# A change to a kernel

A Trainium2 kernel in raw Bass. Each change is traced through the code before it is run; then its result is given, and at the end why.

## The inputs

From the reference program:

~~~python
kernel_name = 'mk_conv_preact_d4_conv_nchw48_r2_64373b'
~~~

The reference program's inputs, by name, type and shape:

~~~text
x: float32 [4, 48, 128, 128]
L0_conv_qkv_w: float32 [144, 48, 1, 1]
L0_conv_dw_w: float32 [144, 1, 3, 3]
L0_conv_proj_w: float32 [48, 48, 1, 1]
L0_conv_temperature: float32 [1, 1, 1]
L1_conv_down_w: float32 [48, 48, 5]
L1_conv_down_b: float32 [48]
L1_conv_right_w: float32 [48, 48, 5]
L1_conv_right_b: float32 [48]
L1_conv_left_w: float32 [48, 48, 5]
L1_conv_left_b: float32 [48]
L2_conv_down_w: float32 [48, 48, 5]
L2_conv_down_b: float32 [48]
L2_conv_right_w: float32 [48, 48, 5]
L2_conv_right_b: float32 [48]
L2_conv_left_w: float32 [48, 48, 5]
L2_conv_left_b: float32 [48]
L3_conv_W1: float32 [48, 16]
L3_conv_b1: float32 [16]
L3_conv_gamma: float32 [8]
L3_conv_beta: float32 [8]
L3_conv_dw_w: float32 [8, 1, 3, 3]
L3_conv_dw_b: float32 [8]
L3_conv_pw_w: float32 [8, 8, 1, 1]
L3_conv_pw_b: float32 [8]
L3_conv_W2: float32 [8, 48]
L3_conv_b2: float32 [48]
~~~

## The kernel

This version passes the check below. Parts that the changes do not touch are left out, as marked.

~~~python
from contextlib import ExitStack
import concourse.bass as bass
from concourse import mybir
ALU = mybir.AluOpType
ACT = mybir.ActivationFunctionType
AX = mybir.AxisListType.X
F32 = mybir.dt.float32
ds = bass.ds
NB, C, H, W = 4, 48, 128, 128
HALF = 64
P = HALF + C
LO, HI = slice(0, C), slice(HALF, P)
K2, J2 = H // 2, W // 2
SUB = K2 * J2
IMG = 2 * SUB
COLS = NB * IMG
BN = 512
NSTAT = IMG // BN
GN_EPS = 1e-5
NORM_FLOOR_SQ = 1e-24
IN_ROWS = 16
IN_COLS = IN_ROWS * W
LOADS = H // IN_ROWS
BLK = 8
NBLK = K2 // BLK
# ... lines 26 to 30 left out
CHUNK = 2048
NCH = COLS // CHUNK
PER = IMG // CHUNK
VCH = 2
V_COLS = 5120
TOK = 48
HID = 16
G = HID // 2
TCOLS = H * W * C // 128
TPAIRS = TCOLS // (2 * TOK)
GROUPS = TPAIRS // 4
GW = W + 2
WQ = 16
NQ = W // WQ
LN_EPS = 1e-5
TWO = 2
# ... lines 47 to 55 stand in the diff
N_BAND = G * 3 * 5
ATT_LINKS = 8
MLP_LINKS = 10
EARLY = 10
class Chain:
    def __init__(self, eng, sem):
        self.eng, self.sem, self.links, self.turn = eng, sem, 0, None
    def enter(self, turn, rate):
        self.turn, self.rate, self.first = turn, rate, self.links
    def leave(self, turns):
        assert self.links == self.first + self.rate, (self.links - self.first, self.rate)
        self.links, self.turn = self.first + turns * self.rate, None
    def link(self, ins):
        ins.then_inc(self.sem, 1)
        self.links += 1
        self.eng.wait_ge(self.sem, self.links if self.turn is None else self.turn * self.rate + self.links)
def build(nc, x, qkv_t, v_w, dw_t, dw_v, proj_t, temp, scan_w, scan_b,
          w1, b1, gamma, beta, gdw, gdw_b, gpw_t, gpw_b, w2, b2,
          ident_c, group_half_c, group_flat_c, saved, flat, out):
    with ExitStack() as ctx:
        def sb(name, shape):
            return ctx.enter_context(nc.sbuf_tensor(name, shape, F32))
        def sem(name):
            return ctx.enter_context(nc.semaphore(name))
# ... lines 80 to 86 stand in the diff
        gn_off = sb("gn_off", [128, NB])
        gn_sq = sb("gn_sq", [128, NB])
        gn_var = sb("gn_var", [128, NB])
        gn_std = sb("gn_std", [128, NB])
        gn_scale = sb("gn_scale", [128, NB])
        gn_shift = sb("gn_shift", [128, NB])
        live_row = sb("live_row", [P, 1])
# ... lines 94 to 100 stand in the diff
        image_n = image[0:P, :].rearrange("p (g n b) -> p g b n", g=2, b=2)
        def cut(at, dims, parts=128):
            n = 1
            for m in dims:
                n *= m
            v = work[0:parts, at:at + n]
            if len(dims) == 2:
                v = v.rearrange("p (a b) -> p a b", a=dims[0])
# ... lines 109 to 115 stand in the diff
        at = 8 * ZSUB
        qkv_sb = cut(at, [3 * C], P)
        at += 3 * C
        qk_w = [cut(at + i * 6 * QK, [3, 2, QK], P) for i in range(2)]
# ... lines 120 to 134 left out
        ones = cut(at + 6 * C, [C], QK)
        at += 7 * C
        dwv_sb, temp_sb, col = cut(at, [9], C), cut(at + 9, [1], C), cut(at + 10, [8], QK)
        at += 18
        zero_row = cut(at, [J2], P)
# ... lines 140 to 173 stand in the diff
        bank_gram, bank_small, bank_wt = bank[2], bank[3], bank[4]
        bank_out = bank[5:7]
        bank_gn = bank[7]
# ... lines 177 to 179 left out
        s_gate_zero = sem("s_gate_zero")
# ... lines 181 to 187 left out
        s_stat = sem("s_stat")
        s_dve = sem("s_dve")
        s_gn_v = sem("s_gn_v")
        s_gn_mm = sem("s_gn_mm")
        s_gn_std = sem("s_gn_std")
        s_gn = sem("s_gn")
# ... lines 194 to 212 left out
        s_tail = sem("s_tail")
        s_back = [sem(f"s_back{i}") for i in range(PER)]
        s_kept_v = sem("s_kept_v")
# ... lines 216 to 223 stand in the diff
        s_xt_p = sem("s_xt_p")
        s_xt_a = sem("s_xt_a")
        s_xt_v = sem("s_xt_v")
        s_hid = sem("s_hid")
        s_gelu = sem("s_gelu")
        s_hid_t = sem("s_hid_t")
        s_hid_a = sem("s_hid_a")
        s_hid_v = sem("s_hid_v")
# ... lines 232 to 238 left out
        s_add = sem("s_add")
        s_res3 = [sem(f"s_res3_{i}") for i in range(2)]
        s_b2 = sem("s_b2")
# ... lines 242 to 250 left out
        SCANS = [(True, False, 0, False), (False, False, 0, True), (True, True, 1, False), (False, True, 2, False)]
        def line(g, along_w, at):
            return image_l[:, g, at % 2, :, at // 2, :] if along_w else image_l[:, g, at % 2, at // 2, :, :]
# ... lines 254 to 264 stand in the diff
        TAPS = [(LO, 0, 0, 1), (LO, 1, 0, 0), (HI, 0, 0, 2), (HI, 1, 0, 1), (LO, 1, 1, 2), (HI, 0, 1, 0)]
        def conv_rows(sub):
            return [(0, 1, -1), (1, 0, 0), (2, 1, 0)] if sub == 0 else [(0, 0, 0), (1, 1, 0), (2, 0, 1)]
        @block.sync
        def _(sp):
            rows = x.rearrange("b c h w -> b c (h w)")
            sp.wait_ge(s_gap, 2)
            with sp.Fori(0, NB) as b:
                with sp.Fori(0, LOADS // 2) as q:
                    for m in range(2):
                        sp.wait_ge(s_split, b * LOADS + q * 2 + m + 1)
                        src = rows[ds(b, 1), :, ds(q * 2 * IN_COLS + m * IN_COLS, IN_COLS)]
                        sp.dma_start(rows_in[m][LO, :], src.rearrange("b c n -> (b c) n")).then_inc(s_load[m], 16)
# ... lines 278 to 287 left out
            for dst, src in gate_consts:
                sp.dma_start(dst, src).then_inc(s_gate_w, 16)
            sp.wait_ge(s_scan_w, 1)
# ... lines 291 to 305 left out
            sp.wait_ge(s_x1, TWO + 2 * 2 * NBLK)
            for half, rows in enumerate((LO, HI)):
                sp.dma_start(saved[0][half, :, 0:2 * IMG], image[rows, 0:2 * IMG]).then_inc(s_save[0], 16)
            for i in range(SAVES):
                sp.wait_ge(s_x1, TWO + (NB - 1) * 2 * NBLK + (i + 1) * 2 * NBLK // SAVES)
                for half, rows in enumerate((LO, HI)):
                    dst, src = (v.rearrange("p (s n) -> p s n", s=2)[:, :, i * IMG // SAVES:(i + 1) * IMG // SAVES]
                                for v in (saved[0][half, :, 2 * IMG:], image[rows, 2 * IMG:]))
                    sp.dma_start(dst, src).then_inc(s_save[1], 16)
            sp.wait_ge(s_save[0], 32)
            sp.wait_ge(s_save[1], 32 * SAVES)
            sp.wait_ge(s_back_gap, KEPT)
            def bring(c):
                for half, rows in enumerate((LO, HI)):
                    sp.dma_start(back[c % PER][rows, :],
                                 saved[0][half, :, c * CHUNK:(c + 1) * CHUNK]).then_inc(s_back[c % PER], 16)
            def save_columns(b, c0, c1):
                for half, rows in enumerate((LO, HI)):
                    sp.dma_start(saved[1][half, :, b * IMG + c0:b * IMG + c1],
                                 image[rows, b * IMG + c0:b * IMG + c1]).then_inc(s_keep[b // 2], 16)
            for c in range(PER):
                bring(c)
            for b in range(NB - 1):
                for m in range(PER):
                    if m < VCH:
                        sp.wait_ge(s_kept_v, b * VCH + m + 1)
                    else:
                        sp.wait_ge(s_kept_p, b * (PER - VCH) + m - VCH + 1)
                    bring((b + 1) * PER + m)
                save_columns(b, 0, IMG)
            sp.wait_ge(s_kept_v, NB * VCH)
            save_columns(NB - 1, 0, VCH * CHUNK)
            sp.wait_ge(s_kept_p, NB * (PER - VCH))
            save_columns(NB - 1, VCH * CHUNK, IMG)
# ... lines 340 to 368 stand in the diff
                    sp.dma_start(grid_out[b][:, part, :],
                                 toks[:, b, :].rearrange("p (c w) -> p c w", c=C)[:, part, :]).then_inc(s_out, 16)
            sp.wait_ge(s_out, 32 * NB)
        @block.gpsimd
        def _(pool):
            pool_chain = Chain(pool, s_pool)
            def ms(v, value):
                pool_chain.link(nc.gpsimd.memset(v, value))
# ... lines 377 to 379 left out
            for m in range(2):
                nc.gpsimd.memset(rows_in[m][32:HALF, :], 0.0).then_inc(s_gap, 1)
# ... lines 382 to 400 left out
            for m in range(KEPT):
                nc.gpsimd.memset(kept[m][32:HALF, :], 0.0).then_inc(s_back_gap, 1)
            pool.wait_ge(s_back_gap, KEPT)
            pool.wait_ge(s_const, 16 * N_CONST)
            pool.wait_ge(s_gate_w, 16 * N_GATE)
            n = 0
            for c in range(G):
                for dx in range(3):
                    for dy in range(3):
                        tap = gdw_sb[:, c * 9 + dy * 3 + dx:c * 9 + dy * 3 + dx + 1]
                        if dy:
                            pool.wait_ge(s_band, n)
                            ins = nc.gpsimd.tensor_scalar(band_tmp[dy - 1], identp[:, dy:dy + 128], tap, None, ALU.mult)
                            ins.then_inc(s_band, 1)
                            pool.wait_ge(s_band, n + 1)
                            nc.gpsimd.tensor_tensor(band[:, c * 3 + dx, :], band[:, c * 3 + dx, :], band_tmp[dy - 1],
                                                    ALU.add).then_inc(s_band, 1)
                            n += 2
                        else:
                            nc.gpsimd.tensor_scalar(band[:, c * 3 + dx, :], identp[:, 0:128], tap, None,
                                                    ALU.mult).then_inc(s_band, 1)
                            n += 1
            assert n == N_BAND
            pool.wait_ge(s_band, N_BAND)
            pool.wait_ge(s_swap, 6 * K2 + 1)
            for g in range(2):
                pool.wait_ge(s_state[g], PASSES * STEPS + 1)
            with pool.Fori(0, NB) as b:
                for m in range(VCH, PER):
# ... lines 430 to 469 stand in the diff
                      (v_sb, v_w), (dwv_sb, dw_v), (proj_sb, proj_t), (temp_sb, temp.partition_broadcast(C))]
            assert len(consts) == N_CONST
            for dst, src in consts:
                act.dma_start(dst, src).then_inc(s_const, 16)
            def split(c):
                m, b, k0 = c % 2, c // LOADS, c % LOADS * BLK
                act.wait_ge(s_load[m], 32 * (c // 2 + 1))
                src = rows_in[m].rearrange("p (k s j q) -> p s k j q", k=BLK, s=2, j=J2)[:, :, :, :, 0]
# ... lines 478 to 486 stand in the diff
                    kk0, rows = 1 - sub, BLK + 1
                    top = isinstance(n, int) and n == 0 and sub == 1
                    bottom = isinstance(n, int) and n == NBLK - 1 and sub == 0
                    if top or bottom:
                        o = sub * ZSUB + (0 if top else BLK + 1) * J2
# ... lines 492 to 503 left out
            def norms(b):
                act.wait_ge(s_sm_v, 5 * b + 1)
                nc.scalar.activation(col[:, 2:3], col[:, 1:2], ACT.Sqrt).then_inc(s_sm_a, 1)
# ... lines 507 to 510 left out
            act.wait_ge(s_gn, 1)
# ... lines 512 to 519 left out
            act.wait_ge(s_gn, 2)
# ... lines 521 to 558 left out
            def normalise(layer, b, c0, c1):
                act.wait_ge(s_gn, 2 * layer + 3 + b // 2)
# ... lines 561 to 572 left out
            def exchange(along_w, i, n):
                def part(rows, s):
# ... lines 575 to 577 left out
                nc.scalar.copy(swap_tmp[HI], part(LO, 1)).then_inc(s_swap, 1)
                own_wait(act, s_swap, n + 2)
                nc.scalar.copy(part(LO, 1), part(HI, 0)).then_inc(s_swap, 1)
                own_wait(act, s_swap, n + 3)
                nc.scalar.copy(part(HI, 0), swap_tmp[HI]).then_inc(s_swap, 1)
            for layer in range(2):
# ... lines 584 to 608 left out
                with act.Fori(0, K2 - 1) as i:
                    for g in range(2):
                        own_wait(act, s_prod[g], 2 * i + (prod0 + 2))
                    exchange(True, K2 - 1 - i, 3 * i + n0)
# ... lines 613 to 631 stand in the diff
                    nc.scalar.activation(hid_t[:, i * 512:(i + 1) * 512], bank[2 + i][:, :], ACT.Gelu).then_inc(s_gelu, 1)
                act.wait_ge(s_gelu, b * 5 + 4)
                nc.scalar.activation(hid_t, hid_t, ACT.Gelu).then_inc(s_gelu, 1)
            def take_turned(b, first, dst):
                for i in range(2):
                    act.wait_ge(s_gt_p, b * 8 + (first + i))
                    nc.scalar.copy(dst[:, i * 512:(i + 1) * 512], bank[i][:, :]).then_inc(s_gt_a, 1)
            def mlp(b, more):
                for i in range(2):
                    act.wait_ge(s_hid_t, b * 4 + (i + 1))
                    nc.scalar.copy(*hidden_views(i)).then_inc(s_hid_a, 1)
                for g in range(0, 4 if more else 0, 2):
                    take_tokens(b + 1, g)
                act.wait_ge(s_ln, b * 2 + 1)
                nc.scalar.activation(s4, s3, ACT.Sqrt).then_inc(s_ln_a, 1)
                for g in range(4, EARLY if more else 0, 2):
                    take_tokens(b + 1, g)
                act.wait_ge(s_ln, b * 2 + 2)
                nc.scalar.copy(n_pad[:, :, 1:1 + W].rearrange("p c (q w) -> p q c w", q=NQ),
                               spm.rearrange("p (q c w) -> p q c w", q=NQ, c=G)).then_inc(s_ln_a, 1)
                take_turned(b, 1, n_t)
                for g in range(EARLY, GROUPS if more else 0, 2):
                    take_tokens(b + 1, g)
# ... lines 655 to 665 stand in the diff
        def _(pe):
            mm = nc.tensor.matmul
            def group_sums(r, parts, groups, c0=0, c1=NB, which=(0, 1)):
                for i in which:
                    pe.wait_ge(s_gn_v, 3 * r + 1 + i)
                    mm(bank_gn[0:parts, i * NB + c0:i * NB + c1], groups, (mean_var[:, :, 0], gn_sq[:, :])[i][0:parts, c0:c1],
                       start=True, stop=True).then_inc(s_gn_mm, 1)
            pe.wait_ge(s_const, 16 * N_CONST)
            group_sums(0, P, group_half[:, :], 0, 1)
            pe.wait_ge(s_wts, 1)
            def query_keys(stages, pairs, slots, gram_free, packed):
# ... lines 677 to 697 left out
                def gram_pair(i):
                    pe.wait_ge(s_qk_sb, pairs + (i + 1 + TWO))
# ... lines 700 to 713 left out
            def key_norms(b):
                own_wait(pe, s_sm_v, 5 * b + 2)
                mm(bank_small[0:C, 0:C], ones, gram_d[:, C:QK], start=True, stop=True).then_inc(s_sm_t, 1)
            def mixing(b):
                own_wait(pe, s_sm_v, 5 * b + 4)
                mm(bank_small[0:C, 64:64 + C], probs_n, proj_sb, start=True, stop=True).then_inc(s_sm_t, 1)
# ... lines 720 to 762 left out
            def step(layer, done, scan, n):
# ... lines 764 to 766 left out
                for g in range(2):
# ... lines 768 to 772 left out
                    mm(dst[:, 0:J2 - 1, :], wt[:, 2], src[:, 1:J2, :], start=False, stop=True).then_inc(s_prod[g], 1)
            for layer in range(2):
# ... lines 775 to 780 left out
                for scan in range(PASSES):
                    if scan == 2:
# ... lines 783 to 790 stand in the diff
                        pe.wait_ge((s_xt_a, s_xt_v)[g % 2], b * (GROUPS // 2) + g // 2)
# ... lines 792 to 798 stand in the diff
                    if after and g % 8 == 0:
                        pe.wait_ge((s_hid_a, s_hid_v)[g // 8], b * 2)
                    lanes = slice(g % 4 * 2 * HID, (g % 4 + 1) * 2 * HID)
                    last = mm(bank[2 + g // 4][lanes, :], w1_sb, x_t[g % 2][0:97, :], start=True, stop=True)
# ... lines 803 to 808 left out
            def mlp(b, more):
# ... lines 810 to 815 left out
                if more:
                    pe.wait_ge(s_xn, b + 2)
# ... lines 818 to 824 left out
                pe.wait_ge(s_add, b * 2 * NQ + TWO)
# ... lines 826 to 848 left out
                for f in range(2):
                    for q in range(NQ):
                        if q % 4 == 0 and f == 0:
                            pe.wait_ge(s_gt_a, b * 4 + (q // 4 + 3))
                        pe.wait_ge(s_add, b * 2 * NQ + (f * NQ + q + 1))
                        mm(bank[6 + q % 2][:, 0:TOK // 2 * WQ], g_t[:, q * 128:(q + 1) * 128],
                           w2_k[:, f * TOK // 2:(f + 1) * TOK // 2, :].rearrange("p a b -> p (a b)"),
                           start=True, stop=True).then_inc(s_proj, 1)
# ... lines 857 to 865 stand in the diff
            link = chain.link
            v = nc.vector
            stat6 = stats[:, :].rearrange("p (b n) -> p b n", b=NB)
            def take_stats(parts, b, c, src):
# ... lines 870 to 877 stand in the diff
                    last.then_inc(s_gn_v, 1)
                if 1 in which:
                    dve.wait_ge(s_gn_mm, 2 * r + 1)
                    link(v.tensor_copy(gn_mean[p, c], bank_gn[p, c]))
                    link(v.tensor_tensor(gn_off[p, c], mean_var[p, c, 0], gn_mean[p, c], ALU.subtract))
                    link(v.tensor_tensor(gn_sq[p, c], gn_off[p, c], gn_off[p, c], ALU.mult))
# ... lines 884 to 893 stand in the diff
                        v.tensor_scalar(gn_shift[p, c], gn_shift[p, c], one_row, None, ALU.add).then_inc(s_gn, 1)
                    else:
                        v.scalar_tensor_tensor(out=gn_shift[p, c], in0=gn_mean[p, c], scalar=-1.0, in1=gn_scale[p, c],
                                               op0=ALU.mult, op1=ALU.mult).then_inc(s_gn, 1)
                    dve.wait_ge(s_gn, r + 1)
            v.memset(bank_out[0][:, :], 0.0)
            v.memset(bank_out[1][:, :], 0.0)
            v.memset(gn_std[:, :], 1.0)
# ... lines 902 to 907 stand in the diff
                    v.tensor_tensor(qk_w[buf][rows, dy, pos, :], qkv_sb[rows, 0:QK], dw_sb[rows, dy * 3 + dx, 0:QK],
                                    ALU.mult)
            for side, dx in ((0, 0), (1, 2)):
                for dy, rows in enumerate((LO, HI)):
# ... lines 912 to 916 left out
            def x_stats(c):
                dve.wait_ge(s_split, c + 1 + TWO)
# ... lines 919 to 922 left out
                last.then_inc(s_stat, 1)
            for c in range(LOADS):
                x_stats(c)
            dve.wait_ge(s_stat, 1 + LOADS)
            group_norm(0, P, NSTAT, 0, 1)
            def take_pair(pairs, i):
                dve.wait_ge(s_qk, pairs + (i + 1 + 4))
                dve.wait_ge(s_gram, pairs + (i + 1))
                v.tensor_copy(qk_sb[i % 2], bank[i % 2][:, 0:4 * QK]).then_inc(s_qk_sb, 1)
            def softmax_step(b, t):
                if t == 0:
                    dve.wait_ge(s_gram, b * PAIRS + (PAIRS + TWO))
# ... lines 935 to 938 left out
                elif t == 1:
                    dve.wait_ge(s_sm_a, 2 * b + 1)
                    link(v.reciprocal(col[:, 3:4], col[:, 2:3]))
                    v.tensor_scalar(gram_d, ident[0:QK, 0:QK], col[:, 3:4], None, ALU.mult).then_inc(s_sm_v, 1)
                elif t == 2:
# ... lines 944 to 948 left out
                    v.tensor_scalar(col[0:C, 5:6], col[0:C, 4:5], -1.0, None, ALU.mult).then_inc(s_sm_v, 1)
                elif t == 3:
                    dve.wait_ge(s_sm_a, 2 * b + 2)
                    link(v.reciprocal(col[0:C, 7:8], col[0:C, 6:7]))
                    v.tensor_scalar(probs_n, probs, col[0:C, 7:8], None, ALU.mult).then_inc(s_sm_v, 1)
# ... lines 954 to 974 left out
            def add_block(b, n, staged, between=None):
                for sub in range(2):
# ... lines 977 to 980 left out
                    v.tensor_tensor(dst, dst, bank_out[sub][0:P, :], ALU.add).then_inc(s_x1, 1)
                    dve.wait_ge(s_x1, b * 2 * NBLK + 2 * n + (sub + 1 + TWO))
# ... lines 983 to 986 left out
            for i in range(PAIRS):
# ... lines 988 to 990 left out
                if i == PAIRS - 3:
                    dve.wait_ge(s_stat, X_STATS)
# ... lines 993 to 1003 left out
            for b in range(NB - 2):
# ... lines 1005 to 1008 left out
                add_block(b, NBLK - 1, None, lambda: pack(b * 2 * NBLK + 3 * NBLK, 0)).then_inc(s_stat, 1)
            take_all(NB - 2)
            dve.wait_ge(s_stat, X_STATS + 2)
            for n in range(NBLK):
# ... lines 1013 to 1016 left out
                if n == NBLK - 1:
                    last.then_inc(s_stat, 1)
# ... lines 1019 to 1026 left out
            last.then_inc(s_stat, 1)
            def step(layer, done, scan, n):
# ... lines 1029 to 1031 left out
                for g in range(2):
                    dve.wait_ge(s_prod[g], done + (layer * PASSES * STEPS + 1))
                    prod = bank[g][0:P, 0:2 * J2].rearrange("p (j b) -> p j b", b=2)
                    v.tensor_tensor(line(g, along_w, at), prod, line(g, along_w, src), ALU.add).then_inc(s_state[g], 1)
            for layer in range(2):
                if layer:
                    for pair in range(2):
                        for u in range(2 * pair, 2 * pair + 2):
                            for m in range(VCH):
                                dve.wait_ge(s_back[m], u * 32 + 32)
                                dst = image[0:P, u * IMG + m * CHUNK:u * IMG + (m + 1) * CHUNK]
                                v.tensor_tensor(dst, dst, back[m], ALU.add).then_inc(s_kept_v, 1)
                            for m in range(PER):
                                if m < VCH:
                                    dve.wait_ge(s_kept_v, VCH * u + (m + 1))
                                else:
                                    dve.wait_ge(s_kept_p, (PER - VCH) * u + (m - VCH + 1))
# ... lines 1049 to 1052 left out
                            last.then_inc(s_stat, 1)
                        if pair == 0:
                            dve.wait_ge(s_stat, X_STATS + NB + 2)
                            group_norm(4, P, NSTAT, 0, 2)
                dve.wait_ge(s_stat, X_STATS + (1 + layer) * NB)
# ... lines 1058 to 1065 left out
                for scan in range(PASSES):
                    for n in range(STEPS):
                        step(layer, scan * STEPS + n, scan, n)
# ... lines 1069 to 1092 stand in the diff
            dev_v = dev.rearrange("p (w f) -> p w f", f=G)
            dev2_v = dev2.rearrange("p (w f) -> p w f", f=G)
# ... lines 1095 to 1101 stand in the diff
                v.tensor_copy(x_t[1][0:96, :], bank[1][0:96, :]).then_inc(s_xt_v, 1)
            def row_norm(b, i):
                if i == 0:
# ... lines 1105 to 1112 left out
                elif i == 1:
                    link(v.tensor_tensor(dev2, dev, dev, ALU.mult))
                    link(v.tensor_reduce(s2, dev2_v, AX, ALU.add))
                    v.tensor_scalar(s3, s2, 1.0 / G, LN_EPS, ALU.mult, ALU.add).then_inc(s_ln, 1)
                elif i == 2:
                    dve.wait_ge(s_ln_a, 2 * b + 1)
                    link(v.reciprocal(s5, s4))
                    link(v.tensor_tensor(dev2_v, dev_v, s5.unsqueeze(2).to_broadcast(per_w), ALU.mult))
                elif i == 3:
                    link(v.tensor_tensor(dev2_v, dev2_v, gam_sb.unsqueeze(1).to_broadcast(per_w), ALU.mult))
                    v.tensor_tensor(spm_v.rearrange("p q c w -> p q w c"),
# ... lines 1124 to 1136 stand in the diff
                    v.tensor_tensor(chm_v[:, 4 * i:4 * i + 4],
                                    bank[i][:, :].rearrange("p (q c w) -> p q c w", q=4, c=G),
                                    pwb_sb.unsqueeze(1).unsqueeze(3).to_broadcast(q4), ALU.add).then_inc(s_pw_used, 1)
                for i in range(2):
                    c4 = [128, NQ, 4, WQ]
                    link(v.tensor_tensor(spm_v[:, :, 4 * i:4 * i + 4, :],
                                         bank[6 + i][:, :].rearrange("p (c q w) -> p q c w", c=4, q=NQ),
                                         dwb_sb[:, 4 * i:4 * i + 4].unsqueeze(1).unsqueeze(3).to_broadcast(c4),
                                         ALU.add))
                dve.wait_ge(s_pw_used, 2 * b + 2)
                link(v.tensor_tensor(chm, chm, spm, ALU.mult))
                if more:
                    take_tokens(b + 1, EARLY + 1)
                v.tensor_tensor(chm_v, chm_v, x1.rearrange("p (q w) c -> p q c w", q=NQ), ALU.mult)\
                    .then_inc(s_gate, 1)
                for g in range(EARLY + 3, GROUPS if more else 0, 2):
                    take_tokens(b + 1, g)
                if even_more:
                    affine(b + 2)
                dve.wait_ge(s_b2, b + 1)
                for f in range(2):
                    for q in range(NQ):
                        dve.wait_ge(s_proj, b * 2 * NQ + (f * NQ + q + 1))
                        dst = toks[:, ds(b, 1), :].rearrange("p b (c w) -> p (b c) w", c=C)
# ... lines 1161 to 1178 stand in the diff
    from concourse.bass_utils import run_bass_kernel_spmd as run
    nc = bacc.Bacc("TRN2", target_bir_lowering=False, num_devices=1)
# ... lines 1181 to 1208 left out
    flat = nc.dram_tensor("flat_rows", (NB, C * H * W), F32).ap()
# ... lines 1210 to 1213 left out
~~~

## The check

Each version is built for the chip and then run in the instruction-level simulator with its race detector on. The run must end, and the outputs must be finite and agree with the reference within bounds. A version can fail by a data race, a semaphore race, a deadlock, NaN or inf, wrong values, a read of memory that it has not written, or a refusal by the build. The simulator fills memory that was never written with NaN and refuses most reads of bytes that still belong to an earlier tile.

## Change 1, to the kernel above

~~~diff
--- before.py
+++ after.py
@@ -47,9 +47,11 @@
 ONE = C
 X_STATS = 1 + NB * LOADS
 SLOTS = (0, 2, 5, 8, 11, 14)
-N_CONST = 11
+N_CONST = 10
 SAVES = 4
 KEPT = 5
+WORK = 13488
+SLICE = 6
 RAW_SAVED = ((32, 32 * SAVES), (64, 96))
 N_GATE = 6 + 2 * G
 N_SCAN_DMA = 6 * 2 + 6 * 10
@@ -80,7 +82,7 @@
         image = sb("image", [128, COLS])
         identp = sb("identp", [128, 130])
         group_half = sb("group_half", [P, P])
-        group_flat = sb("group_flat", [128, 128])
+        group_tok = sb("group_tok", [P, 128])
         stats = sb("stats", [128, NB * NSTAT * 6])
         mean_var = sb("mean_var", [128, NB, 2])
         gn_mean = sb("gn_mean", [128, NB])
@@ -94,7 +96,7 @@
         scan_wt = sb("scan_wt", [P, 6, 3, P])
         band = sb("band", [128, 3 * G, 128])
         gates = sb("gates", [128, 8 * G + 9 * G])
-        work = sb("work", [128, 13300])
+        work = sb("work", [128, WORK])
         ident = identp[:, 1:129]
         one_row = ident[0:P, ONE:ONE + 1]
         image_l = image[0:P, :].rearrange("p (g s k j b) -> p g s k j b", g=2, s=2, k=K2, b=2)
@@ -109,7 +111,7 @@
             elif len(dims) == 3:
                 v = v.rearrange("p (a b c) -> p a b c", a=dims[0], b=dims[1])
             return v
-        rows_in = [band[0:P, :, :].rearrange("p a b -> p (a b)")[:, 0:IN_COLS], cut(13300 - IN_COLS, [IN_COLS], P)]
+        rows_in = [band[0:P, :, :].rearrange("p a b -> p (a b)")[:, 0:IN_COLS], cut(WORK - IN_COLS, [IN_COLS], P)]
         blk_z = [cut(i * 2 * ZSUB, [2 * ZSUB], P) for i in range(2)]
         blk_n = [cut((2 + i) * 2 * ZSUB, [2 * ZSUB], P) for i in range(2)]
         blk_2 = [r.rearrange("p (e s n) -> p e s n", e=2, s=2) for r in rows_in]
@@ -140,34 +142,36 @@
         at += J2
         qk_sb = [cut(at + i * 4 * C * 2, [4 * C * 2]) for i in range(2)]
         at += 16 * C
-        assert at <= 13300 - IN_COLS, at
-        back = [cut(i * CHUNK, [CHUNK], P) for i in range(PER)]
-        kept = back + [cut((PER + i) * CHUNK, [CHUNK], P) for i in range(KEPT - PER)]
-        nat = cut(KEPT * CHUNK, [CHUNK], P)
-        swap_tmp = cut((PER + 2) * CHUNK, [2, 64, 2], P)
-        toks = image[:, 0:NB * TCOLS].rearrange("p (b n) -> p b n", b=NB)
-        xn = image[:, NB * TCOLS:NB * TCOLS + TCOLS]
-        hid = image[:, COLS - 2048:COLS]
+        assert at <= WORK - IN_COLS, at
+        nat = cut(0, [CHUNK], P)
+        at = WORK - KEPT * CHUNK
+        kept = [cut(at + i * CHUNK, [CHUNK], P) for i in range(KEPT)]
+        back = kept[0:PER]
+        swap_tmp = cut(at - 256, [2, 64, 2], P)
+        toks = image[:, :].rearrange("p (b n) -> p b n", b=NB)[:, :, 0:TCOLS]
+        hid = image[:, TCOLS:IMG]
         x_t = [cut(i * 512, [512]) for i in range(2)]
-        at = 1024
+        n_pad = cut(1024, [G, GW])
+        at = 1024 + G * GW
         w1_sb = cut(at, [2 * HID], 97)
         at += 2 * HID
         pw_k = cut(at, [G, WQ])
         at += 128
         w2_k = cut(at, [TOK, WQ])
         at += TOK * WQ
-        n_pad = cut(at, [G, GW])
-        at += G * GW
+        assert at <= WORK - KEPT * CHUNK, at
+        at = WORK - KEPT * CHUNK
         hid_t = cut(at, [2048])
         at += 2048
         dev, dev2, n_t, g_t, chm, spm = (cut(at + i * 1024, [1024]) for i in range(6))
         at += 6 * 1024
         s1, s2, s3, s4, s5 = (cut(at + i * 128, [128]) for i in range(5))
         at += 5 * 128
-        assert at <= 13300, at
+        assert at <= WORK, at
         gdw_sb = gates[:, 0:72]
         gam_sb, bet_sb, dwb_sb, pwb_sb, pwr_sb = (gates[:, 72 + 8 * i:80 + 8 * i] for i in range(5))
         band_tmp = [sb(f"band_tmp{i}", [128, 128])[:, :] for i in range(2)]
+        pick = band_tmp[0][:, 0:WQ]
         w2r_sb = sb("w2r_sb", [128, TOK])
         b2_sb = sb("b2_sb", [128, TOK])
         bank = [ctx.enter_context(nc.psum_tensor(f"bank{i}", [128, 512], F32)) for i in range(8)]
@@ -216,8 +220,8 @@
         s_kept_p = sem("s_kept_p")
         s_x2 = [sem(f"s_x2_{i}") for i in range(KEPT)]
         s_res = sem("s_res")
-        s_nat = sem("s_nat")
-        s_flat = [sem(f"s_flat{g}") for g in range(2)]
+        s_first = [sem(f"s_first{g}") for g in range(2)]
+        s_flat = [[sem(f"s_flat{g}{i}") for i in range(2)] for g in range(2)]
         s_tok = [sem(f"s_tok{b}") for b in range(NB)]
         s_band = sem("s_band")
         s_xn = sem("s_xn")
@@ -254,11 +258,18 @@
         def step_at(forward, n):
             return (n, n + 1) if forward else (STEPS - n, STEPS - 1 - n)
         def rows_home(t):
+            if t == 0:
+                return nat.rearrange("p (b n) -> p b n", b=2)
+            g, n = (t - 1) // NBLK, (t - 1) % NBLK
+            v = image[0:P, g * 2 * IMG:(g + 1) * 2 * IMG].rearrange("p (b n) -> p b n", b=2)
+            return v[:, :, n * 2 * BN:(n + 1) * 2 * BN]
+        lines = flat.rearrange("b (c k q w) -> q b c k w", c=C, k=K2, q=2)
+        def send_rows(queue, t, parity):
             g, n = t // NBLK, t % NBLK
-            if n == 0:
-                return nat.rearrange("p (b n) -> p b n", b=2)
-            v = image[0:P, g * 2 * IMG:(g + 1) * 2 * IMG].rearrange("p (b n) -> p b n", b=2)
-            return v[:, :, (n - 1) * 2 * BN:n * 2 * BN]
+            for i in range(2):
+                queue.dma_start(lines[parity, 2 * g + i, :, n * BLK:(n + 1) * BLK, :],
+                                rows_home(t)[(LO, HI)[parity], i, :].rearrange("p (k w) -> p k w", k=BLK))\
+                    .then_inc(s_flat[g][i] if n else s_first[g], 16)
         def hidden_views(i):
             return (hid[:, i * 512:(i + 1) * 512].rearrange("p (g t c) -> p t g c", g=4, t=4),
                     bank[2 + i][:, :].rearrange("p (t g c) -> p t g c", t=4, g=4))
@@ -340,29 +351,46 @@
             sp.wait_ge(s_keep[0], 64)
             sp.wait_ge(s_keep[1], 96)
             halves = saved[1].rearrange("w c (g s n) -> c w g s n", g=2, s=2)
-            for t in range(2 * NBLK):
-                if t >= KEPT:
-                    sp.wait_ge(s_res, t - KEPT + 1)
+            def bring_kept(t):
                 g, n = t // NBLK, t % NBLK
                 for parity, rows in enumerate((LO, HI)):
                     sp.dma_start(kept[t % KEPT][rows, :].rearrange("p (w n) -> p w n", w=2),
                                  halves[:, :, g, parity, n * 2 * BN:(n + 1) * 2 * BN]).then_inc(s_x2[t % KEPT], 16)
-            for b in range(NB):
-                if b % 2 == 0:
-                    sp.wait_ge(s_nat, 64 * (b // 2 + 1))
-                    sp.wait_ge(s_flat[b // 2], 64 * (NBLK - 1))
+            def bring_tokens(b):
+                sp.wait_ge(s_stat, X_STATS + 2 * NB + 1 + b // 2)
+                sp.wait_ge(s_first[b // 2], 64)
+                sp.wait_ge(s_flat[b // 2][b % 2], 32 * (NBLK - 1))
                 sp.dma_start(toks[:, b, :], flat[b].rearrange("(p n) -> p n", p=128)).then_inc(s_tok[b], 16)
+            for t in range(KEPT):
+                bring_kept(t)
+            for t in range(NBLK):
+                sp.wait_ge(s_res, t + 1)
+                send_rows(sp, t, 0)
+                if t + KEPT < NBLK:
+                    bring_kept(t + KEPT)
+            for t in range(NBLK, NBLK + KEPT):
+                bring_kept(t)
+                if t == NBLK + 2:
+                    bring_tokens(0)
+            for t in range(NBLK, 2 * NBLK):
+                sp.wait_ge(s_res, t + 1)
+                send_rows(sp, t, 0)
+                send_rows(sp, t, 1)
+                if t + KEPT < 2 * NBLK:
+                    bring_kept(t + KEPT)
+                if t == NBLK:
+                    bring_tokens(1)
+            bring_tokens(2)
+            bring_tokens(3)
             grid = flat.rearrange("b (c h w) -> b h c w", c=C, h=H)
             grid_out = out.rearrange("b c h w -> b h c w")
             def residual(b):
-                sp.wait_ge(s_xn, b + 1)
+                sp.wait_ge(s_xt_p, (b + 1) * GROUPS)
                 sp.dma_start(toks[:, b, :].rearrange("p (c w) -> p c w", c=C), grid[b]).then_inc(s_res3[b % 2], 16)
             residual(0)
-            residual(1)
             for b in range(NB):
-                if b + 2 < NB:
-                    sp.wait_ge(s_b2, b + 1)
-                    residual(b + 2)
+                if b + 1 < NB:
+                    residual(b + 1)
                 for f in range(2):
                     sp.wait_ge(s_add, TWO + (2 * b + f + 1) * NQ)
                     part = slice(f * TOK // 2, (f + 1) * TOK // 2)
@@ -430,40 +458,42 @@
                     pool.wait_ge(s_back[m], b * 32 + 32)
                     dst = image[0:P, ds(b * IMG + m * CHUNK, CHUNK)]
                     nc.gpsimd.tensor_tensor(dst, dst, back[m], ALU.add).then_inc(s_kept_p, 1)
-            pool.wait_ge(s_res, 2 * NBLK)
-            pool.wait_ge(s_nat, 128)
             ms(w1_sb, 0.0)
-            ms(n_pad, 0.0)
-            for m in range(2):
-                nc.gpsimd.memset(x_t[m][96:128, :], 1.0).then_inc(s_gate_zero, 1)
-            pool.wait_ge(s_gate_zero, 2)
             pool.dma_start(w1_sb[0:TOK, 0:HID], w1).then_inc(s_gate_const, 16)
             pool.dma_start(w1_sb[TOK:2 * TOK, HID:2 * HID], w1).then_inc(s_gate_const, 16)
             pool.dma_start(w1_sb[96:97, 0:HID], b1).then_inc(s_gate_const, 16)
             pool.dma_start(w1_sb[96:97, HID:2 * HID], b1).then_inc(s_gate_const, 16)
             pool.wait_ge(s_band, N_BAND)
-            nc.gpsimd.tensor_copy(s1[:, 0:WQ], ident[:, 0:WQ]).then_inc(s_band, 1)
+            nc.gpsimd.tensor_copy(pick, ident[:, 0:WQ]).then_inc(s_band, 1)
             n = N_BAND + 1
             for c in range(1, G):
                 pool.wait_ge(s_band, n)
-                nc.gpsimd.tensor_tensor(s1[:, 0:WQ], s1[:, 0:WQ], ident[:, c * WQ:(c + 1) * WQ],
+                nc.gpsimd.tensor_tensor(pick, pick, ident[:, c * WQ:(c + 1) * WQ],
                                         ALU.add).then_inc(s_band, 1)
                 n += 1
             pool.wait_ge(s_band, n)
             for o in range(G):
-                nc.gpsimd.tensor_scalar(pw_k[:, o, :], s1[:, 0:WQ], pwr_sb[:, o:o + 1], None, ALU.mult)
+                nc.gpsimd.tensor_scalar(pw_k[:, o, :], pick, pwr_sb[:, o:o + 1], None, ALU.mult)
             for e in range(TOK):
-                last = nc.gpsimd.tensor_scalar(w2_k[:, e, :], s1[:, 0:WQ], w2r_sb[:, e:e + 1], None, ALU.mult)
+                last = nc.gpsimd.tensor_scalar(w2_k[:, e, :], pick, w2r_sb[:, e:e + 1], None, ALU.mult)
             last.then_inc(s_band, 1)
+            pool.wait_ge(s_first[0], 64)
+            pool.wait_ge(s_stat, X_STATS + 2 * NB + 1)
+            ms(n_pad, 0.0)
+            for m in range(2):
+                nc.gpsimd.memset(x_t[m][96:128, :], 1.0).then_inc(s_gate_zero, 1)
             with pool.Fori(0, NB // 2) as t:
                 for m in range(2):
                     pool.wait_ge(s_res3[m], 16 * t + 16)
                     v = toks[:, ds(2 * t + m, 1), :].rearrange("p b (c w) -> p (b c) w", c=C)
-                    nc.gpsimd.tensor_tensor(v, v, b2_sb[:, :].unsqueeze(2).to_broadcast([128, C, W]),
-                                            ALU.add).then_inc(s_b2, 1)
+                    for c in range(0, C, SLICE):
+                        last = nc.gpsimd.tensor_tensor(v[:, c:c + SLICE, :], v[:, c:c + SLICE, :],
+                                                       b2_sb[:, c:c + SLICE].unsqueeze(2).to_broadcast([128, SLICE, W]),
+                                                       ALU.add)
+                    last.then_inc(s_b2, 1)
         @block.scalar
         def _(act):
-            consts = [(identp[:, :], ident_c), (group_half[:, :], group_half_c), (group_flat[:, :], group_flat_c),
+            consts = [(identp[:, :], ident_c), (group_half[:, :], group_half_c),
                       (qkv_sb[LO, :], qkv_t), (qkv_sb[HI, :], qkv_t),
                       (dw_sb[LO].rearrange("p a b -> p (a b)"), dw_t.partition_broadcast(C)),
                       (dw_sb[HI].rearrange("p a b -> p (a b)"), dw_t.partition_broadcast(C)),
@@ -478,9 +508,9 @@
                 nc.scalar.copy(image_l[:, b // 2, :, k0:k0 + BLK, :, b % 2], src).then_inc(s_split, 1)
             for c in range(LOADS):
                 split(c)
-            def deviation(r, c0=0, c1=NB):
+            def deviation(r, c0=0, c1=NB, parts=128):
                 act.wait_ge(s_gn_v, 3 * r + 3)
-                nc.scalar.activation(gn_std[:, c0:c1], gn_var[:, c0:c1], ACT.Sqrt).then_inc(s_gn_std, 1)
+                nc.scalar.activation(gn_std[0:parts, c0:c1], gn_var[0:parts, c0:c1], ACT.Sqrt).then_inc(s_gn_std, 1)
             deviation(0, 0, 1)
             def stage(b, n, m):
                 for sub in range(2):
@@ -613,19 +643,13 @@
                 for g in range(2):
                     act.wait_ge(s_state[g], (layer + 1) * (PASSES * STEPS + 1))
                 exchange(True, 0, n0 + 3 * (K2 - 1))
-            lines = flat.rearrange("b (c k q w) -> q b c k w", c=C, k=K2, q=2)
-            for t in range(2 * NBLK):
-                g, n = t // NBLK, t % NBLK
+            for t in range(NBLK):
                 act.wait_ge(s_res, t + 1)
-                for parity, part in enumerate((LO, HI)):
-                    for i in range(2):
-                        act.dma_start(lines[parity, 2 * g + i, :, n * BLK:(n + 1) * BLK, :],
-                                      rows_home(t)[part, i, :].rearrange("p (k w) -> p k w", k=BLK))\
-                            .then_inc(s_flat[g] if n else s_nat, 16)
-            deviation(6)
+                send_rows(act, t, 1)
+            deviation(6, 0, 2, 128)
             def take_tokens(b, g):
                 act.wait_ge(s_xt_p, b * GROUPS + (g + 1))
-                nc.scalar.copy(x_t[0][0:96, :], bank[0][0:96, :]).then_inc(s_xt_a, 1)
+                nc.scalar.copy(x_t[g % 2][0:96, :], bank[g % 2][0:96, :]).then_inc((s_xt_a, s_xt_v)[g % 2], 1)
             def gelu_twice(b):
                 for i in range(4):
                     act.wait_ge(s_hid, b * GROUPS + 4 * (i + 1))
@@ -655,11 +679,16 @@
                 take_turned(b, 7, g_t)
                 if more:
                     gelu_twice(b + 1)
-            for g in range(0, GROUPS, 2):
+            for g in range(GROUPS):
                 take_tokens(0, g)
             act.wait_ge(s_gate_zero, 2)
+            act.wait_ge(s_res, 2 * NBLK)
             gelu_twice(0)
-            with act.Fori(0, NB - 1) as b:
+            act.wait_ge(s_first[1], 64)
+            act.wait_ge(s_xn, 2)
+            mlp(0, True)
+            deviation(7, 2, NB, 128)
+            with act.Fori(1, NB - 1) as b:
                 mlp(b, True)
             mlp(NB - 1, False)
         @block.tensor
@@ -783,8 +812,16 @@
                         pe.wait_ge(s_swap, (2 * layer + 1) * 3 * K2 + 1)
                     for n in range(STEPS):
                         step(layer, scan * STEPS + n, scan, n)
-            group_sums(6, 128, group_flat[:, :])
+            def token_sums(r, c0, c1):
+                pe.wait_ge(s_gn_v, 3 * r + 1)
+                mm(bank_gn[0:P, c0:c1], group_half[:, :], mean_var[0:P, c0:c1, 0], start=True, stop=True)
+                mm(bank_gn[:, 2 * NB + c0:2 * NB + c1], group_tok[:, :], mean_var[0:P, c0:c1, 0],
+                   start=True, stop=True).then_inc(s_gn_mm, 1)
+                pe.wait_ge(s_gn_v, 3 * r + 2)
+                mm(bank_gn[:, NB + c0:NB + c1], group_tok[:, :], gn_sq[0:P, c0:c1], start=True, stop=True).then_inc(s_gn_mm, 1)
+            token_sums(6, 0, 2)
             pe.wait_ge(s_gate_const, 16 * 4)
+            pe.wait_ge(s_gate_zero, 2)
             def tokens(b, g0, g1, after=True):
                 def turn_tokens(g):
                     if g >= 2:
@@ -792,7 +829,7 @@
                     for t in range(4):
                         o = (4 * g + t) * 2 * TOK
                         last = nc.tensor.transpose(bank[g % 2][0:2 * TOK, t * 128:(t + 1) * 128],
-                                                   xn[:, o:o + 2 * TOK], ident)
+                                                   toks[:, b, o:o + 2 * TOK], ident)
                     last.then_inc(s_xt_p, 1)
                 def hidden(g):
                     pe.wait_ge((s_xt_a, s_xt_v)[g % 2], b * (GROUPS // 2) + (g // 2 + 1))
@@ -857,9 +894,11 @@
             pe.wait_ge(s_xn, 1)
             tokens(0, 0, GROUPS, False)
             pe.wait_ge(s_band, N_BAND + G + 1)
-            with pe.Fori(0, NB - 1) as b:
-                mlp(b, True)
-            mlp(NB - 1, False)
+            mlp(0, True)
+            pe.wait_ge(s_add, 2 * NQ + TWO)
+            token_sums(7, 2, NB)
+            for b in range(1, NB):
+                mlp(b, b + 1 < NB)
         @block.vector
         def _(dve):
             chain = Chain(dve, s_dve)
@@ -870,8 +909,9 @@
                 dst = stat6[0:parts, ds(b, 1), ds(c * 6, 6)].rearrange("p b n -> p (b n)")
                 return v.bn_stats(dst, src)
             def group_norm(r, parts, n_stat, c0=0, c1=NB, which=(0, 1, 2)):
-                with_ones = 2 <= r < 6
+                with_ones, to_tokens = 2 <= r < 6, r >= 6
                 p, c = slice(0, parts), slice(c0, c1)
+                q = slice(0, 128) if to_tokens else p
                 if 0 in which:
                     for b in range(c0, c1):
                         last = v.bn_aggr(mean_var[p, b, :], stat6[p, b, 0:6 * n_stat])
@@ -884,10 +924,13 @@
                     v.tensor_tensor(gn_sq[p, c], gn_sq[p, c], mean_var[p, c, 1], ALU.add).then_inc(s_gn_v, 1)
                 if 2 in which:
                     dve.wait_ge(s_gn_mm, 2 * r + 2)
-                    v.tensor_scalar(gn_var[p, c], bank_gn[p, NB + c0:NB + c1], GN_EPS, None, ALU.add).then_inc(s_gn_v, 1)
+                    v.tensor_scalar(gn_var[q, c], bank_gn[q, NB + c0:NB + c1], GN_EPS, None, ALU.add).then_inc(s_gn_v, 1)
                     dve.wait_ge(s_gn_std, r + 1)
-                    link(v.reciprocal(gn_scale[p, c], gn_std[p, c]))
-                    if with_ones:
+                    link(v.reciprocal(gn_scale[q, c], gn_std[q, c]))
+                    if to_tokens:
+                        v.scalar_tensor_tensor(out=gn_shift[:, c], in0=bank_gn[:, 2 * NB + c0:2 * NB + c1], scalar=-1.0,
+                                               in1=gn_scale[:, c], op0=ALU.mult, op1=ALU.mult).then_inc(s_gn, 1)
+                    elif with_ones:
                         link(v.tensor_scalar(gn_scale[p, c], gn_scale[p, c], live_row[:, :], None, ALU.mult))
                         link(v.scalar_tensor_tensor(out=gn_shift[p, c], in0=gn_mean[p, c], scalar=-1.0,
                                                     in1=gn_scale[p, c], op0=ALU.mult, op1=ALU.mult))
@@ -902,6 +945,8 @@
             v.memset(gn_var[:, :], 1.0).then_inc(s_stat, 1)
             dve.wait_ge(s_const, 16 * N_CONST)
             link(v.tensor_scalar(live_row[:, :], one_row, -1.0, 1.0, ALU.mult, ALU.add))
+            v.tensor_copy(group_tok[:, :].rearrange("p (g n) -> p g n", n=8),
+                          group_half[:, 0:C].rearrange("p (g n) -> p g n", n=3)[:, :, 0:1].to_broadcast([P, 16, 8]))
             dve.wait_ge(s_zero, 1)
             for rows, pos, buf, dx in TAPS:
                 for dy in range(3):
@@ -1069,24 +1114,32 @@
                 dve.wait_ge(s_swap, (6 + layer * 3) * K2 + 1)
                 for g in range(2):
                     dve.wait_ge(s_state[g], (layer + 1) * (PASSES * STEPS + 1))
-            for t in range(2 * NBLK):
+            def relayout(t):
                 g, n = t // NBLK, t % NBLK
                 dve.wait_ge(s_x2[t % KEPT], 32 * (t // KEPT + 1))
                 if t:
                     dve.wait_ge(s_res, t)
-                if t == NBLK:
-                    dve.wait_ge(s_nat, 64)
                 state = image[0:P, g * 2 * IMG:(g + 1) * 2 * IMG].rearrange("p (w n) -> p w n", w=2)
-                state = state[:, :, n * 2 * BN:(n + 1) * 2 * BN].rearrange("p w (n b) -> p w n b", b=2)
-                v.tensor_tensor(rows_home(t).rearrange("p b (n w) -> p w n b", w=2), state,
-                                kept[t % KEPT].rearrange("p (w n b) -> p w n b", w=2, b=2), ALU.add).then_inc(s_res, 1)
-            for b in range(NB):
-                dve.wait_ge(s_tok[b], 16)
-                for c in range(TCOLS // BN):
-                    last = take_stats(128, b, c, toks[:, b, c * BN:(c + 1) * BN])
-            last.then_inc(s_stat, 1)
+                state = state[:, :, n * 2 * BN:(n + 1) * 2 * BN].rearrange("p w (n b) -> p b w n", b=2)
+                o = rows_home(t).rearrange("p b (n w) -> p b w n", w=2)
+                x2 = kept[t % KEPT].rearrange("p (w n b) -> p b w n", w=2, b=2)
+                for i in range(2):
+                    last = v.tensor_tensor(o[:, i], state[:, i], x2[:, i], ALU.add)
+                last.then_inc(s_res, 1)
+            def rows_stats(t):
+                g, n = t // NBLK, t % NBLK
+                dve.wait_ge(s_res, t + 1)
+                for i in range(2):
+                    for h in range(2):
+                        last = take_stats(P, 2 * g + i, 2 * n + h, rows_home(t)[:, i, h * BN:(h + 1) * BN])
+                if n == NBLK - 1:
+                    last.then_inc(s_stat, 1)
+            for t in range(NBLK):
+                relayout(t)
+            for t in range(NBLK):
+                rows_stats(t)
             dve.wait_ge(s_stat, X_STATS + 2 * NB + 1)
-            group_norm(6, 128, TCOLS // BN)
+            group_norm(6, P, NSTAT, 0, 2)
             per_w = [128, W, G]
             x1 = hid.rearrange("p (w f) -> p w f", f=HID)[:, :, 0:G]
             x2 = hid.rearrange("p (w f) -> p w f", f=HID)[:, :, G:HID]
@@ -1095,7 +1148,8 @@
             chm_v = chm.rearrange("p (q c w) -> p q c w", q=NQ, c=G)
             spm_v = spm.rearrange("p (q c w) -> p q c w", q=NQ, c=G)
             def affine(b):
-                v.tensor_scalar(xn, toks[:, ds(b, 1), :].rearrange("p b n -> p (b n)"), gn_scale[:, ds(b, 1)],
+                xn = toks[:, ds(b, 1), :].rearrange("p b n -> p (b n)")
+                v.tensor_scalar(xn, xn, gn_scale[:, ds(b, 1)],
                                 gn_shift[:, ds(b, 1)], ALU.mult, ALU.add).then_inc(s_xn, 1)
             def take_tokens(b, g):
                 dve.wait_ge(s_xt_p, b * GROUPS + (g + 1))
@@ -1124,13 +1178,17 @@
                                     dev2.rearrange("p (q w f) -> p q w f", q=NQ, f=G),
                                     bet_sb.unsqueeze(1).unsqueeze(1).to_broadcast([128, NQ, WQ, G]),
                                     ALU.add).then_inc(s_ln, 1)
-            def mlp(b, more, even_more):
+            def mlp(b, more, even_more, behind=None):
                 for i in range(4):
                     row_norm(b, i)
+                    if behind and i < 2:
+                        behind(NBLK + 3 + i)
                     if more:
                         take_tokens(b + 1, 2 * i + 1)
                 for g in range(9, EARLY if more else 0, 2):
                     take_tokens(b + 1, g)
+                for t in range(5, NBLK if behind else 0):
+                    behind(NBLK + t)
                 dve.wait_ge(s_gt_p, 8 * b + 6)
                 for i in range(2):
                     q4 = [128, 4, G, WQ]
@@ -1161,18 +1219,28 @@
                         dst = dst[:, f * TOK // 2:(f + 1) * TOK // 2, q * WQ:(q + 1) * WQ]
                         v.tensor_tensor(dst, dst, bank[6 + q % 2][:, 0:TOK // 2 * WQ].rearrange("p (c w) -> p c w", w=WQ),
                                         ALU.add).then_inc(s_add, 1)
+            relayout(NBLK)
+            relayout(NBLK + 1)
+            dve.wait_ge(s_tok[0], 16)
             affine(0)
+            for t in range(NBLK + 2, 2 * NBLK):
+                relayout(t)
+            for t in range(3):
+                rows_stats(NBLK + t)
+            dve.wait_ge(s_tok[1], 16)
+            affine(1)
+            dve.wait_ge(s_xn, 2)
             dve.wait_ge(s_gate_zero, 2)
             dve.wait_ge(s_gate_w, 16 * N_GATE)
-            for g in range(1, GROUPS, 2):
-                take_tokens(0, g)
-            affine(1)
-            with dve.Fori(0, NB - 2) as b:
-                chain.enter(b, MLP_LINKS)
-                mlp(b, True, True)
-                chain.leave(NB - 2)
-            mlp(NB - 2, True, False)
-            mlp(NB - 1, False, False)
+            dve.wait_ge(s_first[1], 64)
+            mlp(0, True, False, rows_stats)
+            dve.wait_ge(s_stat, X_STATS + 2 * NB + 2)
+            group_norm(7, P, NSTAT, 2, NB)
+            for b in range(2, NB):
+                dve.wait_ge(s_tok[b], 16)
+            affine(2)
+            for b in range(1, NB):
+                mlp(b, b + 1 < NB, b + 2 < NB)
 def kernel(**inputs):
     import numpy as np
     import concourse.bacc as bacc
~~~

### Trace

**Step 1. Hunks in order.**
- Constants: `N_CONST` 10, `WORK` 13488, `SLICE` 6.
- `group_flat` gives way to `group_tok` [112,128].
- `work` layout: `nat` at 0, `kept`/`back` at 3248, `swap_tmp` at 2992, `toks` strided by IMG, `hid` at image 6144:8192, the MLP buffers and `pick` moved.
- Semaphores: `s_nat` removed; `s_first[2]` and `s_flat[2][2]` added.
- `rows_home` now puts t=8 in g0 slot 7; `send_rows` added.
- sp: order of kept, token and residual loads.
- pool: constants built earlier, sliced b2 add.
- act: parity 1 sends for t<8, all of image 0's token takes, `deviation` split.
- PE: `token_sums`, `mlp` unrolled. DVE: `relayout`, `rows_stats`, norms 6 and 7, `mlp` unrolled.

**Step 2. Space.** Are the bytes there? Floats per partition: image 32768, identp 130, group_half 112, group_tok 128, stats 384, mean_var 8, seven gn tensors 28, live_row 1, scan_wt 2016, band 3072, gates 136, work 13488, band_tmp 256, w2r and b2 96. The sum is 52623, or 210492 bytes, against about 208 KiB. It fits among the printed tensors. The constants list now has identp, group_half, qkv×2, dw×2, v, dwv, proj and temp: 10.

**Step 3. Work map.** `nat` 0..2048; `x_t` 0..1024; `n_pad` 1024..2064; `w1_sb` ..2096; `pw_k` ..2224; `w2_k` ..2992; `swap_tmp` 2992..3248; `kept` 3248..13488. `hid_t` starts at 3248 and the s buffers end at 12080. Both asserts hold. `w1_sb`, `pw_k` and `w2_k` touch neither `nat`, `swap_tmp` nor `kept`, so removing pool's `s_res` wait frees nothing live.
`kept[4]` (11440..13488) now coincides with `rows_in[1]`, which it did not before. Its gap memset sits behind left-out lines 382 to 400. Those waits already had to protect work 0..10240, and pool next overwrites `band`, the storage of `rows_in[0]`. The exact wait is unseen, so some risk remains.

**Step 4. `rows_home`.** t=0 uses `nat`; t=1 uses g0 slot 0; t=7 slot 6; t=8 g0 slot 7 (7168..8192 and 15360..16384); t=9 g1 slot 0; t=15 g1 slot 6. Each relayout writes the slot whose state the previous one read, after `dve.wait_ge(s_res, t)`. The two halves have shape [P,2,512] with the same element mapping as before. `last.then_inc` covers both on the in-order queue.

**Step 5. Kept loads.** `bring_kept(5..7)` follow s_res 1..3. t=8..12 use slots 3,4,0,1,2, last read by t=3..7, and sp has passed s_res 8. t=13,14,15 follow s_res 9,10,11, and their slots' last readers were 8, 9 and 10. The DVE wait for t=8 is `s_x2[3]` ≥ 64, which matches two loads of 32.

**Step 6. Sends and token loads.** `s_first[g]` totals 2 images × 2 parities × 16 = 64. `s_flat[g][i]` totals 7×2×16 = 224 = `32 * (NBLK - 1)`. The Trainium skill's DMA page warns that partial counts say nothing when DMAs share a semaphore; here every wait asks for the full total. `bring_tokens(0)` overwrites image 0..6144: sends are closed by `s_flat[0][0]`, statistics by s_stat +1. Slots 6 and 7 lie outside. `bring_tokens(2)` and `(3)` wait for s_stat +2, after `rows_stats(15)`.

**Step 7. Can sp and DVE stall each other?** DVE needs `s_tok[0]` before relayout 10; sp issues it after `bring_kept(10)` without needing s_res above 8. sp then stands at `bring_tokens(2)` until s_stat +2, which DVE reaches in `mlp(0)` through `behind(13..15)`. DVE's `s_b2` wait, needing `residual(0)`, comes later. act needs s_res 16 before the first Gelu, and sp serves all g1 sends and loads alone. No cycle forms.

**Step 8. `x_t`, `n_pad`, `hid`.** pool waits `s_first[0]` and s_stat +1 before writing over `nat`. act writes `x_t` after `s_xt_p`, behind `affine(0)` and `s_tok[0]`, which needed `s_first[0]`. PE waits `s_gate_zero` 2 for row 96. `hid` covers the homes of t=7 and t=8 for image 0: act waits `s_first[1]` and `s_xn` 2, which follows `rows_stats(8)`; DVE waits `s_first[1]` too. `hid_t` waits for s_res 16.

**Step 9. act now increments `s_xt_v` eight times.** DVE's first increment waits `s_xt_p` ≥ 18, and PE sends that only after image 0's groups. The increments are thus ordered, and image 1's counts start at 8 as `b * (GROUPS // 2)` expects.

**Step 10. Norms 6 and 7.** Token partition p holds 6144 elements, so 8 partitions are 3 channels; the 16×8 broadcast of every third column fits that, provided `group_half` has groups of three, whose contents are not printed. Each partition's 16 statistics of 512 cover its 8192 elements, equally weighted. `s_gn_v` reaches 21 then 24, `s_gn_mm` 14 then 16, `s_gn_std` 8. `token_sums` writes separate columns of bank 7. Does a later `start=True` destroy the earlier sums? The PSUM page says only bits are cleared and data stays, and nothing accumulates here. The shift reads one PSUM tensor, with `gn_scale` in SBUF linked beforehand.

**Step 11. Bank 7 against `mlp`.** PE waits s_add 2·8+2 = 18 before `token_sums(7)`, so `mlp(0)`'s results were consumed. In `mlp(1)` the wait `s_xn` ≥ 3 needs `affine(2)`, after DVE's last read of `bank_gn`. Lines 810 to 815 precede that wait and are unseen, but the wait on s_add, which guards banks 6 and 7, stands later still.

**Step 12. Residuals.** `residual(b)` overwrites normalised tokens after `s_xt_p` ≥ 16(b+1), when all transposes are complete. `residual(2)` reuses `s_res3[0]` only after the s_add of image 0, which needed `s_b2` 1, hence pool's wait on 16. `residual(1)` waits for `s_xt_p` ≥ 32, which PE reaches in `mlp(0)` from tokens that `affine(1)` already gave. pool's eight slices are disjoint, and each core keeps its own order.

**Step 13. Merged views.** `"p b n -> p (b n)"` now has b stride 8192 with n 6144. b has size 1, and `take_stats` already merges a sliced size-one b over stride 96, so the builder accepts such a view.

**Step 14. Pool constants.** `pick` in `band_tmp[0]` is written after `s_band` N_BAND, when the band reads are over. Counts end at N_BAND+9 = `N_BAND + G + 1`. The DVE copy into `group_tok` follows the `s_const` wait, and later DVE increments cover it for PE.

**Step 15. Weighing.** No fault was followed to failure. The riskiest new access is the write of `hid` over rows still being sent, closed by `act.wait_ge(s_first[1], 64)` with `act.wait_ge(s_xn, 2)`. Residual doubt lies in `kept[4]` over `rows_in[1]` and in unseen constants. The forecast is a pass.

Verdict before the run: it passes the check (chance of passing: 79 in 100).

### Result

The version passed the check. It also gave the right result on a Trainium2 chip.

## Why change 1 passed

A near version failed with a data race:

~~~text
RaceCondition: Single-core race (core 0)
WRITE(image) without proper synchronization with prior op READ(image) which is DVE instruction #3039, but this WRITE is only synchronized with DVE instructions through #3038.
Prior Instruction I-20247 : DVE BNStats wait:S[s_res]>=9 out=[dt.float32@stats_set+192:[[384, 112], [1, 6]]] in=[dt.float32@image_set+7168:[[32768, 112], [1, 512]]] 
Current Instruction I-20267 : DVE TensorCopy wait:S[s_hid_t]>=3 out=[dt.float32@image_set+7168:[[32768, 128], [32, 4], [128, 4], [1, 32]]] in=[dt.float32@bank4_set:[[512, 128], [1, 512]]]  update:S[s_hid_v]++1
~~~

From that version to this one:

~~~diff
--- before.py
+++ after.py
@@ -1230,4 +1230,5 @@
             dve.wait_ge(s_tok[1], 16)
             affine(1)
+            dve.wait_ge(s_xn, 2)
             dve.wait_ge(s_gate_zero, 2)
             dve.wait_ge(s_gate_w, 16 * N_GATE)
~~~

The closest place is `hid`, now `image[:, TCOLS:IMG]`, columns 6144 to 8192. `rows_home(8)` puts rows of image 2 at 7168 to 8192, and `rows_stats(NBLK)` reads them on DVE. In `mlp(0)` DVE copies turned hidden values into the same columns. `dve.wait_ge(s_xn, 2)` keeps this right. `affine(1)` comes after those statistics on DVE's in-order queue, so its `s_xn` increment shows them finished before DVE goes on.

The near version differs by that line alone, and its message names the pair. I-20247 is a BNStats read at image+7168, with output at stats+192 (image 2, first block). I-20267 is the TensorCopy into image+7168 that updates `s_hid_v`. The write was synchronized only through #3038, and the read is #3039. Likely #3038 is the last `relayout` instruction, covered through `s_res`.

The deciding rule comes from the message: queue order on DVE alone does not count as synchronization for this write after read. The Vector page reports stale data for a same-engine read-after-write with no semaphore between and states nothing on this order. The full version also ran correctly on a chip; no chip result is shown for the near version.

The trace in hindsight. The forecast was right. Step 8 reached the right buffer but closed it with the wrong line. It says of DVE only "DVE waits `s_first[1]` too", which orders the sends and not the statistics. Step 15 is false in "closed by `act.wait_ge(s_first[1], 64)` with `act.wait_ge(s_xn, 2)`": ACT copies `hidden_views(0)` and `(1)`, columns 6144 to 7168, while block 8 starts at 7168 and DVE writes it. The closing line is `dve.wait_ge(s_xn, 2)`. Step 8's "homes of t=7 and t=8 for image 0" is false for t=8, whose rows there belong to image 2. The other numbers recount correctly. Step 3 rested on left-out memset waits, step 10 on unprinted `group_half` contents and step 11 on left-out lines; the pass settles all three for the simulator.

To carry over. When a change moves a scratch buffer onto columns that an earlier instruction of the same Vector queue still reads, find for each writing engine and each half of the buffer a semaphore wait or an explicit drain that covers that read; a wait on another engine for the other half does not close it.
